# A change to a kernel

A Trainium2 kernel in raw Bass. Each change is traced through the code before it is run; then its result is given, and at the end why.

## The inputs

The reference program's inputs, by name, type and shape:

~~~text
x: float32 [6250, 128]
src: int32 [200000]
dst: int32 [200000]
L0_gnn_W1: float32 [256, 128]
L0_gnn_b1: float32 [128]
L0_gnn_W2: float32 [128, 1]
L0_gnn_b2: float32 [1]
L0_gnn_Wl: float32 [128, 128]
L0_gnn_bl: float32 [128]
L1_gnn_W1: float32 [128, 128]
L1_gnn_b1: float32 [128]
L1_gnn_R1: float32 [128, 128]
L1_gnn_W2: float32 [128, 128]
L1_gnn_b2: float32 [128]
L1_gnn_R2: float32 [128, 128]
~~~

## The kernel

This version passes the check below. Parts that the changes do not touch are left out, as marked.

~~~python
import numpy as np
from contextlib import ExitStack
import concourse.bass as bass
from concourse import mybir
from concourse.alu_op_type import AluOpType as ALU
F32 = mybir.dt.float32
# ... lines 7 to 12 stand in the diff
P = 128
NODES = 6250
EDGES = 200000
D = 128
TILES = -(-NODES // P)
NODES_PAD = TILES * P
LAST_ROWS = NODES - (TILES - 1) * P
PAD_NODE = NODES_PAD - 1
SUB = 8
CHUNKS = 2 * SUB * -(-EDGES // (P * 2 * SUB))
# ... lines 23 to 26 left out
assert FULL_PARTS == P - 1 and REST > 0 and PAD_NODE >= NODES
GROUP = 4
BLOCK = 64
NEAR = 32
LTILES = TILES + 1
SLOTS_MAX = EDGES + GROUP + EDGES // P + (GROUP + 1) * TILES + 2 * BLOCK
ZERO_ROW = NODES_PAD
TABLE_ROWS = NODES_PAD + P
BUCKETS = P
HEAD, TAIL = 4, 3
PASS = HEAD + TAIL
PASSES = TILES // PASS
assert PASSES * PASS == TILES
INFO = 4
PICK_AT = INFO + NEAR
# ... lines 42 to 54 stand in the diff
RCOLS = RANGE * P
assert RANGE * RANGES == TILES and BANK < RCOLS <= 2 * BANK and RANGE == PASS
CAP_BY_RANK = ((25, 16, 15, 14) + (13,) * 2 + (12,) * 3 + (11,) * 4 + (10,) * 5 + (9,) * 6 + (8,) * 6 + (7,) * 5
               + (6,) * 5 + (5,) * 4 + (4,) * 3 + (3, 2))
assert len(CAP_BY_RANK) == TILES
# ... lines 60 to 65 left out
assert max(CAP) <= NEAR
class Count:
    def __init__(self, eng, sem):
        self.eng, self.sem, self.base, self.n = eng, sem, 0, 0
    def of(self, eng):
        self.eng = eng
        return self
    def did(self, instruction):
        instruction.then_inc(self.sem, 1)
        self.n += 1
    def wait(self, but=0):
        self.eng.wait_ge(self.sem, self.base + (self.n - but))
def turn(eng, turns):
    eng.sem_inc(turns, 1)
def bc(ap, shape):
    return ap.to_broadcast(shape)
def gnn(nc, x_in, src_in, dst_in, w1_in, b1_in, w2_in, b2_in, wl_in, bl_in,
        gw1_in, gb1_in, gr1_in, gw2_in, gb2_in, gr2_in, out):
    def dram(name, shape, dt=F32):
        return nc.dram_tensor(name, shape, dt).ap()
# ... lines 86 to 93 stand in the diff
    chosen = dram("chosen", [RANGES, P, TILES, RCOLS], U8)
    slots = dram("slots", [P, SLOT_GROUPS * GROUP], I32)
    slot_tile = dram("slot_tile", [1, SLOT_GROUPS], I32)
# ... lines 97 to 104 stand in the diff
            def sb(name, shape, dt=F32):
                return ctx.enter_context(nc.sbuf_tensor(name + tag, shape, dt))
            def ps(name, shape, dt=F32):
                return ctx.enter_context(nc.psum_tensor(name + tag, shape, dt))
            def sem(name):
                return ctx.enter_context(nc.semaphore(name + tag))
            return sb, ps, sem
        sb, ps, sem = tensors(whole)
        turns = sem("turns")
# ... lines 114 to 120 stand in the diff
        ident_b = sb("ident_b", [P, P], BF16)
        above_b = sb("above_b", [P, P], BF16)
# ... lines 123 to 127 left out
        tile_ids = sb("tile_ids", [1, LTILES, BLOCK // GROUP], I32)
        iota_block = sb("iota_block", [P, BLOCK])
        one_up = sb("one_up", [P, 1])
        node = sb("node", [P, TILES])
        node_i = sb("node_i", [P, TILES], I32)
        degree = sb("degree", [P, TILES])
        rank = sb("rank", [P, TILES], I32)
# ... lines 135 to 137 left out
        row_info = sb("row_info", [P, LTILES, 4], I32)
        near = sb("near", [P, TILES, NEAR], I32)
        pick_of = sb("pick_of", [P, TILES, TILES], BF16)
        tile_info = sb("tile_info", [1, 4 * LTILES + 4], I32)
        G_OFF, N_BLOCKS, B_OFF, QUICK_OFF, BODIES, SLOW = (
            0, LTILES, 2 * LTILES, 3 * LTILES, 4 * LTILES, 4 * LTILES + 1)
        lists = ExitStack()
# ... lines 145 to 150 stand in the diff
            iota_i = sb("iota_i", [P, P], I32)
            iota_ci = sb("iota_ci", [P, 1], I32)
            iota_bi = sb("iota_bi", [P, BLOCK], I32)
            ends_i = [sb(f"ends_i{k}", [P, CHUNKS + SUB], I32) for k in range(2)]
# ... lines 155 to 158 left out
            digit_i = sb("digit_i", [P, CHUNKS + SUB], I32)
# ... lines 160 to 177 left out
            def _(sp):
# ... lines 179 to 184 left out
                                 ends[FULL_PARTS * CHUNKS:EDGES].rearrange("(p c) -> p c", p=1)
                                 ).then_inc(ends_loaded[k], 16)
# ... lines 187 to 192 stand in the diff
                pool.iota(iota_i[:, :], [[1, P]], base=0, channel_multiplier=0).then_inc(iota_made, 1)
                pool.iota(iota_ci[:, :], [[1, 1]], base=0, channel_multiplier=1).then_inc(iota_made, 1)
# ... lines 195 to 199 left out
            def _(dve):
                own = steps.of(dve)
# ... lines 202 to 204 left out
                own.did(dve.tensor_copy(iota_row[:, :], iota_i[:, :]))
                own.did(dve.tensor_copy(iota_col[:, :], iota_ci[:, :]))
                own.did(dve.tensor_copy(node[:, :], node_i[:, :]))
                own.did(dve.tensor_copy(iota_block[:, :], iota_bi[:, :]))
# ... lines 209 to 211 left out
                own.did(dve.tensor_copy(each_lo[:, :, :], bc(iota_row[:, :].unsqueeze(2), [P, P, SUB])))
                own.did(dve.tensor_scalar(each_hi[:, :, :], bc(iota_row[:, 0:TILES].unsqueeze(2), [P, TILES, SUB]),
                                          float(P), None, ALU.mult))
                own.did(dve.tensor_scalar(ident[:, :], iota_row[:, :], iota_col[:, :], None, ALU.is_equal))
                own.did(dve.tensor_scalar(ident_b[:, :], iota_row[:, :], iota_col[:, :], None, ALU.is_equal))
                own.did(dve.tensor_scalar(above_b[:, :], iota_row[:, :], iota_col[:, :], None, ALU.is_gt))
                own.did(dve.tensor_scalar(up_row[:, :], iota_row[:, :], 1.0, None, ALU.add))
                own.did(dve.tensor_scalar(one_up[:, :], iota_col[:, :], 1.0, None, ALU.add))
# ... lines 220 to 225 stand in the diff
                own.wait()
                own.did(dve.tensor_copy(lo_b[:, :], digit_i[:, :]))
                own.wait()
                own.did(dve.tensor_scalar(digit_i[:, :], ends_i[1][:, :], 7, None, ALU.arith_shift_right))
                own.wait()
                own.did(dve.tensor_scalar(hi_b[:, :], digit_i[:, :], float(P), None, ALU.mult))
                own.wait()
                dve.sem_inc(digits_made, 1)
                for b in range(SUBS):
                    p, cols = b % 2, slice(b * SUB, (b + 1) * SUB)
                    dve.wait_ge(hist_did, b + 1)
                    dve.tensor_tensor(one_lo[p][:, :, :], bc(lo_b[:, cols].unsqueeze(1), [P, P, SUB]),
                                      each_lo[:, :, :], ALU.is_equal)
                    dve.tensor_tensor(one_hi[p][:, :, :], bc(hi_b[:, cols].unsqueeze(1), [P, TILES, SUB]),
                                      each_hi[:, :, :], ALU.is_equal).then_inc(ones_made, 1)
                dve.wait_ge(hist_did, SUBS + 3)
                own.did(dve.tensor_copy(degree[:, :], hist[:, :]))
# ... lines 243 to 247 left out
                own.did(dve.tensor_tensor_scan(upto[:, :], bc(ones[:, 0:1], [P, TILES]), total[:, :],
                                               0.0, ALU.mult, ALU.add))
# ... lines 250 to 255 left out
            def _(pe):
# ... lines 257 to 270 left out
                pe.matmul(within[:, :], above[:, :], degree[:, :], start=True,
                          stop=True).then_inc(prefix_did, 1)
                pe.matmul(totals[:, :], ones[:, :], degree[:, :], start=True,
                          stop=True).then_inc(prefix_did, 1)
        HALVES = ((0, 0, HEAD), (1, HEAD, TAIL))
        def rstd_steps(dve, own, stats, mean, spread, rstd):
# ... lines 277 to 281 left out
            own.did(dve.tensor_scalar(mean[:, :], mean[:, :], 0.5, None, ALU.mult))
            own.did(dve.tensor_tensor(spread[:, :], spread[:, :], spread[:, :], ALU.mult))
            own.did(dve.tensor_scalar(rstd[:, :], rstd[:, :], 1.0 / D, 1e-5, ALU.mult, ALU.add))
            own.wait()
            own.did(dve.scalar_tensor_tensor(rstd[:, :], spread[:, :], 0.25, rstd[:, :], ALU.mult, ALU.add))
            own.wait()
        with nc.cleanup_on_exit(), ExitStack() as ctx:
# ... lines 289 to 311 stand in the diff
            b1 = sb("f_b1", [1, 2 * D])
            stats = sb("f_stats", [P, TILES, 6])
# ... lines 314 to 319 left out
            most_made = sem("n_most_made")
            most_spread = sem("n_most_spread")
# ... lines 322 to 330 stand in the diff
            h_made = sem("f_h_made")
            h_turned = [sem(f"f_h_turned{q}") for q in range(2)]
# ... lines 333 to 337 left out
            block = ctx.enter_context(nc.Block())
            @block.sync
# ... lines 340 to 352 stand in the diff
                    e, rows = i % 2, slice(i * RCOLS, (i + 1) * RCOLS)
# ... lines 354 to 356 left out
                                 node_a[e][:, :, :]).then_inc(ab_stored[e], 16)
# ... lines 358 to 371 stand in the diff
                for t in range(TILES):
                    pool.indirect_dma_start(fetched[:, t, :], None, nbrs,
                                            bass.IndirectOffsetOnAxis(record[:, t, 0:1], 0)
                                            ).then_inc(block_fetched[t // PASS], 16)
                for g in range(PASSES):
                    pool.wait_ge(block_fetched[g], PASS * 16)
            @block.scalar
            def _(act):
# ... lines 380 to 383 left out
                for i in range(PASSES):
                    for q, first, n in HALVES:
                        t = i * PASS + first
# ... lines 387 to 389 left out
                    for q, first, n in HALVES:
# ... lines 391 to 393 left out
                        act.copy(rows_of[:, i * PASS + first:i * PASS + first + n, OWN_B_AT:OWN_H_AT],
# ... lines 395 to 398 left out
            def _(pe):
                pe.wait_ge(w_loaded, 3 * 16)
                pe.wait_ge(h_made, 1)
                for i in range(PASSES):
                    for q, first, n in HALVES:
                        t = i * PASS + first
# ... lines 405 to 409 left out
                    for q, first, n in HALVES:
                        t = i * PASS + first
# ... lines 412 to 421 left out
                pe.matmul(all_most[:, :], bc(most[:, :], [P, P]), ident[:, :], start=True,
                          stop=True).then_inc(most_spread, 1)
            @block.vector
# ... lines 425 to 440 stand in the diff
                own.wait()
                own.did(dve.tensor_reduce(most[:, :], degree[:, :], AX.X, ALU.max))
                dve.wait_ge(x_loaded, 32)
# ... lines 444 to 449 left out
                own.did(dve.tensor_tensor(h[:, :, :], h[:, :, :], bc(mean[:, :].unsqueeze(2), [P, TILES, D]),
                                          ALU.subtract))
# ... lines 452 to 531 stand in the diff
                listed.wait()
                own.did(dve.tensor_reduce(most_load[:, :], load[:, :], AX.X, ALU.max))
                own.wait()
                own.did(dve.tensor_scalar(most_load[:, :], most_load[:, :], float(BLOCK - NEAR), None, ALU.add))
                own.wait()
# ... lines 537 to 556 stand in the diff
                own.did(dve.tensor_scalar(slow[:, :], slow[:, :], float(BLOCK), None, ALU.is_gt))
                own.wait()
                own.did(dve.tensor_scalar(fast[:, :], slow[:, :], -1.0, 1.0, ALU.mult, ALU.add))
                own.wait()
                picks_of = record[:, :, PICK_AT:OWN_B_AT]
                own.did(dve.tensor_scalar(picks_of, picks_of, fast[:, :], None, ALU.mult))
                own.did(dve.tensor_scalar(load[:, :], load[:, :], fast[:, :], None, ALU.mult))
                own.wait()
                own.did(dve.scalar_tensor_tensor(load[:, :], degree[:, :], slow[:, :], load[:, :],
                                                 ALU.mult, ALU.add))
                own.wait()
                own.did(dve.tensor_copy(record[:, :, 1], load[:, :]))
# ... lines 569 to 571 left out
        row_picks = osb("row_picks", [P, TILES, TILES], I32)
        with ExitStack() as ctx:
# ... lines 574 to 581 left out
            looked = [sb(f"k_looked{p}", [P, PASS, BUCKETS]) for p in range(2)]
# ... lines 583 to 587 left out
            counted = sem("k_counted")
# ... lines 589 to 597 left out
            def _(pool):
                pool.wait_ge(ranked, 1)
                for t in range(TILES):
                    pool.indirect_dma_start(meta, bass.IndirectOffsetOnAxis(rank[:, t:t + 1], 0),
                                            record[:, t, :], None).then_inc(recorded, 16)
                pool.wait_ge(recorded, TILES * 16)
            @block.sync
            def _(sp):
                sp.wait_ge(recorded, TILES * 16)
                for a in range(RANGES):
                    of_a = slice(a * RANGE, (a + 1) * RANGE)
                    sp.dma_start(row_info[:, of_a, :], by_rank[a, :, :, 0:INFO]).then_inc(info_loaded, 16)
                    sp.dma_start(near[:, of_a, :], by_rank[a, :, :, INFO:INFO + NEAR]).then_inc(info_loaded, 16)
# ... lines 611 to 614 left out
            def _(pe):
# ... lines 616 to 618 left out
                last.then_inc(counted, 1)
                pe.wait_ge(totals_made, 1)
                pe.matmul(higher[:, :], below[:, :], total[:, :], start=True, stop=True).then_inc(counted, 1)
# ... lines 622 to 631 left out
            def _(dve):
# ... lines 633 to 635 left out
                full = [P, TILES, BUCKETS]
# ... lines 637 to 640 left out
                dve.wait_ge(counted, 1)
# ... lines 642 to 649 left out
                dve.wait_ge(counted, 2)
# ... lines 651 to 655 left out
                for i in range(PASSES):
                    dve.wait_ge(ranks_spread, i + 1)
                    tiles, seen = slice(i * PASS, (i + 1) * PASS), looked[i % 2]
# ... lines 659 to 668 left out
        with ExitStack() as ctx:
# ... lines 670 to 693 left out
            def _(sp):
                for q in range(2):
                    sp.wait_ge(tile_copied[q], PASSES)
# ... lines 697 to 786 left out
        with ExitStack() as ctx:
# ... lines 788 to 791 left out
            fetched = sb("l_fetched", [P, BLOCK], I32)
            valid = sb("l_valid", [P, BLOCK])
# ... lines 794 to 797 left out
            block_fetched = sem("l_block_fetched")
# ... lines 799 to 809 left out
            def _(dve):
                def body(t, blocks, before):
# ... lines 812 to 815 left out
                    with dve.Fori(0, blocks) as b:
# ... lines 817 to 823 left out
                        dve.tensor_scalar(at[:, :], at[:, :], float(BLOCK), None, ALU.add).then_inc(v_did, 1)
                        dve.tensor_scalar(valid[:, :], iota_block[:, :], left[:, :], None,
                                          ALU.is_lt).then_inc(v_did, 1)
# ... lines 827 to 829 left out
                        dve.wait_ge(block_fetched, n * 16 + 16)
                        dve.scalar_tensor_tensor(shifted[:, :], fetched[:, :], float(-ZERO_ROW), valid[:, :],
                                                 ALU.add, ALU.mult).then_inc(v_did, 1)
# ... lines 833 to 843 left out
            def _(pool):
                def body(t, blocks, before):
                    with pool.Fori(0, blocks) as b:
# ... lines 847 to 850 left out
                        pool.indirect_dma_start(fetched[:, :], None, nbrs,
                                                bass.IndirectOffsetOnAxis(where[:, 0:1], 0)
                                                ).then_inc(block_fetched, 16)
# ... lines 854 to 912 left out
        with nc.cleanup_on_exit(), ExitStack() as ctx:
# ... lines 914 to 947 left out
            own_loaded = [sem(f"a_own_loaded{a}") for a in range(RANGES)]
# ... lines 949 to 981 left out
            def _(sp):
# ... lines 983 to 1002 left out
                def load_own(a):
                    sp.dma_start(own_b[:, a * RANGE:(a + 1) * RANGE, :], rows_by_rank[a, :, :, OWN_B_AT:OWN_H_AT]
                                 ).then_inc(own_loaded[a], 16)
# ... lines 1006 to 1012 left out
                sp.dma_start(w2_row[:, :], bc(w2_in.rearrange("k o -> o k"), [P, D])).then_inc(w_loaded, 16)
                sp.dma_start(b2[:, :], bc(b2_in.rearrange("(o n) -> o n", o=1), [P, 1])).then_inc(w_loaded, 16)
# ... lines 1015 to 1129 left out
            def _(pe):
                def turn_own(a, h, first, count):
                    pe.wait_ge(own_loaded[a], 16)
# ... lines 1133 to 1201 left out
            def _(dve):
# ... lines 1203 to 1208 left out
                def compare(n):
# ... lines 1210 to 1214 left out
                    dve.tensor_scalar(choice[m % 3][:, s, :], pick_row[n % A_PICKS][:, :], one_up[:, :], None,
                                      ALU.is_equal, saturate=False).then_inc(choice_made, 1)
# ... lines 1217 to 1268 left out
                def weigh_tile(u):
                    at, size = A_PLACES[u][0], CAP[u]
                    full, mine = [P, size, D], ring[:, at:at + size, :]
                    dve.wait_ge(landed[u % A_FLOWS], A_LANDED[u])
                    if u % RANGE == 0:
                        dve.wait_ge(own_loaded[u // RANGE], 16)
# ... lines 1275 to 1279 left out
                    dve.tensor_reduce(value[:, FIRST[u]:FIRST[u] + size], mine, AX.X, ALU.add).then_inc(logit_made, 1)
# ... lines 1281 to 1321 left out
                with dve.Fori(0, bodies) as j:
# ... lines 1323 to 1329 left out
                    full = [P, GROUP, D]
                    dve.tensor_tensor(far_rows[:, :, :], far_rows[:, :, :], bc(own_b[:, bass.ds(tile, 1), :], full),
                                      ALU.add).then_inc(far_did, 1)
                    dve.tensor_tensor(far_cell[:, :], far_slots[:, :],
                                      bc(row_at[:, bass.ds(tile, 1)], [P, GROUP]), ALU.bitwise_or
# ... lines 1335 to 1337 left out
                    dve.scalar_tensor_tensor(far_rows[:, :, :], far_rows[:, :, :], 0.0,
                                             bc(w2_row[:, :].unsqueeze(1), full), ALU.max, ALU.mult
# ... lines 1340 to 1342 left out
                    dve.tensor_reduce(far_logit[:, :], far_rows[:, :, :], AX.X, ALU.add).then_inc(far_did, 1)
# ... lines 1344 to 1349 left out
        M_RING = 8
        SCALED = 6
# ... lines 1352 to 1358 stand in the diff
            return k // TILES * len(PILED) + sum(u <= k % TILES for u in PILED)
        with ExitStack() as ctx:
# ... lines 1361 to 1364 left out
            mass = [sb(f"b_mass{e}", [P, RANGE, P]) for e in range(M_RING)]
# ... lines 1366 to 1373 stand in the diff
            wl = sb("b_wl", [P, D])
# ... lines 1375 to 1390 left out
            x_clear = sem("b_x_clear")
# ... lines 1392 to 1401 left out
            rows_stored = [sem(f"b_rows_stored{e}") for e in range(2)]
# ... lines 1403 to 1408 left out
            def wait_stored(eng, e, times):
                eng.wait_ge(stored[e], times * 16)
                eng.wait_ge(rows_stored[e], times * ROWS_STORED)
            @block.sync
            def _(sp):
                sp.dma_start(wl[:, :], wl_in).then_inc(w_loaded, 16)
                sp.dma_start(bl[:, :], bl_in.rearrange("(o n) -> o n", o=1)).then_inc(w_loaded, 16)
                def load_fin(cb):
# ... lines 1417 to 1421 left out
                    if cb < RANGES - 1:
                        sp.dma_start(x[e][:, :, :], x_in[cb * RCOLS:(cb + 1) * RCOLS, :].rearrange(
                            "(t p) f -> p t f", p=P)).then_inc(fin_loaded[e], 16)
                    else:
                        sp.wait_ge(x_clear, 1)
                        first = cb * RCOLS
                        sp.dma_start(x[e][:, 0:RANGE - 1, :], x_in[first:(TILES - 1) * P, :].rearrange(
                            "(t p) f -> p t f", p=P)).then_inc(fin_loaded[e], 16)
                        sp.dma_start(x[e][0:LAST_ROWS, RANGE - 1, :], x_in[(TILES - 1) * P:NODES, :]
                                     ).then_inc(fin_loaded[e], 16)
                def store_fin(cb):
                    e, rows = cb % 2, slice(cb * RCOLS, (cb + 1) * RCOLS)
                    sp.wait_ge(h1_made, cb + 1)
                    sp.dma_start(table1[0][rows, :].rearrange("(t p) f -> p t f", p=P), h1[e][:, :, :]
                                 ).then_inc(stored[e], 16)
                for a in range(RANGES):
                    sp.dma_start(h_row[:, a * RANGE:(a + 1) * RANGE, :], rows_by_rank[a, :, :, OWN_H_AT:RECORD]
# ... lines 1439 to 1447 left out
            def _(pool):
                def store_rows(cb, c):
# ... lines 1450 to 1457 stand in the diff
                    pool.wait_ge(rest_weighed, k + 1)
                    pool.dma_start(flat[e], masks[u * P:(u + 1) * P, cb * RCOLS:(cb + 1) * RCOLS],
# ... lines 1460 to 1464 left out
                for e in range(2):
                    pool.wait_ge(rows_stored[e], (RANGES + 1 - e) // 2 * ROWS_STORED)
            @block.scalar
            def _(act):
                def finish(cb):
# ... lines 1470 to 1472 left out
                    act.activation(h1[cb % 2][:, :, :], h1[cb % 2][:, :, :], ACT.Relu).then_inc(h1_made, 1)
# ... lines 1474 to 1528 left out
            def _(dve):
                own = Count(dve, b_did)
                def heat(k):
                    cb, u, e = k // TILES, k % TILES, k % 3
                    full, first = [P, SCALED, P], cb * RANGE
                    if k >= 3:
                        dve.wait_ge(weighed_made, k - 2)
                    dve.tensor_tensor(onehot[e][:, :, :],
                                      bc(pick_of[:, u, first:first + SCALED].unsqueeze(2), full),
                                      bc(up_row[:, :].unsqueeze(1), full), ALU.is_equal).then_inc(hot, 1)
# ... lines 1539 to 1576 left out
                def join(cb):
# ... lines 1578 to 1596 left out
                    dve.tensor_tensor(h1[e][:, :, :], h1[e][:, :, :], bc(rstd[:, :].unsqueeze(2), [P, RANGE, D]),
                                      ALU.mult).then_inc(centred, 1)
# ... lines 1599 to 1601 left out
                for k in range(BLOCKS + AHEAD):
# ... lines 1603 to 1615 left out
                    if cb == RANGES - 1 and u == TILES // 2 - 2:
                        wait_stored(dve, last, (RANGES - 1) // 2)
                        dve.memset(x[last][:, RANGE - 1, :], 0.0).then_inc(x_clear, 1)
# ... lines 1619 to 1636 left out
        with ExitStack() as ctx:
# ... lines 1638 to 1646 left out
            own_rows = [sb(f"c_own_rows{e}", [P, RANGE, D]) for e in range(2)]
# ... lines 1648 to 1661 left out
            own_loaded = [sem(f"c_own_loaded{e}") for e in range(2)]
# ... lines 1663 to 1700 left out
            def _(sp):
# ... lines 1702 to 1718 left out
                def load_source(layer, c):
# ... lines 1720 to 1722 left out
                    sp.dma_start(source[i % 2][:, :, :],
# ... lines 1724 to 1737 stand in the diff
                        load_choice(first + c)
# ... lines 1739 to 1756 left out
            def _(pool):
                def node_of(u):
                    return bass.IndirectOffsetOnAxis(row_info[:, u, 2:3], 0)
                def gather_tile(layer, u):
# ... lines 1761 to 1764 left out
                    for j in range(CAP[u]):
                        pool.indirect_dma_start(ring[:, at + j, :], None, table1[layer % 2],
# ... lines 1767 to 1856 left out
            def _(pe):
                def turn_own(i):
                    a, (h, first, count) = i // 2, HALVES[i % 2]
                    pe.wait_ge(own_loaded[a % 2], (a // 2 + 1) * 16)
# ... lines 1861 to 1942 left out
            def _(dve):
# ... lines 1944 to 1974 left out
                def join_far(layer, a, h, first, count):
                    no, tiles = range_no(layer, a), slice(first, first + count)
# ... lines 1977 to 1988 left out
                def add_own(layer, a, h, first, count):
# ... lines 1990 to 1992 left out
                    if h == 0:
                        dve.wait_ge(own_loaded[e], ((RANGES + a) // 2 + 1) * 16)
                        dve.wait_ge(stored[no % 2], stored_count(no - 2))
                    dve.tensor_tensor(new[no % 2][:, first:first + count, :], turned[:, 0:count, :],
                                      own_rows[e][:, first:first + count, :], ALU.add).then_inc(new_made, 1)
# ... lines 1998 to 2078 left out
~~~

## The check

Each version is built for the chip and then run in the instruction-level simulator with its race detector on. The run must end, and the outputs must be finite and agree with the reference within bounds. A version can fail by a data race, a semaphore race, a deadlock, NaN or inf, wrong values, a read of memory that it has not written, or a refusal by the build. The simulator fills memory that was never written with NaN and refuses most reads of bytes that still belong to an earlier tile.

## Change 1, to the kernel above

~~~diff
--- before.py
+++ after.py
@@ -7,6 +7,7 @@
 BF16 = mybir.dt.bfloat16
 I32 = mybir.dt.int32
 U8 = mybir.dt.uint8
+I16 = mybir.dt.int16
 F8 = mybir.dt.float8e4
 ACT = mybir.ActivationFunctionType
 AX = mybir.AxisListType
@@ -42,13 +43,16 @@
 OWN_B_AT = PICK_AT + TILES
 OWN_H_AT = OWN_B_AT + D
 RECORD = OWN_H_AT + D
+NO_CODE = (1 << 13) - 1
+assert NO_CODE // P > TILES
 PITCH_BITS = 13
 PITCH = 1 << PITCH_BITS
 assert PITCH > ZERO_ROW + BLOCK
 SPARE_GROUP = SLOTS_MAX // GROUP + 1
 SLOT_GROUPS = SPARE_GROUP + BLOCK // GROUP
-ROUNDS = BLOCK // 8
 NEAR_ROUNDS = NEAR // 8
+PICK_ROUNDS = -(-TILES // 8)
+CLEARS, EARLY_CLEARS, CLEARS_AHEAD = 4 * TILES, 96, 4
 BANK = 512
 RANGES = 7
 RANGE = TILES // RANGES
@@ -86,8 +90,7 @@
     table_a = dram("table_a", [TABLE_ROWS, D])
     h0_t = dram("h0_t", [P, NODES_PAD])
     table1 = [dram(f"table1_{m}", [TABLE_ROWS, D]) for m in range(2)]
-    own_x = dram("own_x", [NODES_PAD, D])
-    own_h = dram("own_h", [NODES_PAD, D])
+    own_xh = dram("own_xh", [NODES_PAD, 2 * D])
     nbrs = dram("nbrs", [EDGES_PAD, 1], I32)
     meta = dram("meta", [NODES_PAD, RECORD], I32)
     picks = dram("picks", [TILES, NODES_PAD], BF16)
@@ -97,8 +100,7 @@
     masks = dram("masks", [NODES_PAD, PITCH])
     mask_cells = masks.rearrange("r (c o) -> (r c) o", o=1)
     by_rank = meta.rearrange("(b a p) c -> a p b c", p=P, a=RANGES)
-    x_by_rank = own_x.rearrange("(b a p) f -> a p b f", p=P, a=RANGES)
-    h_by_rank = own_h.rearrange("(b a p) f -> a p b f", p=P, a=RANGES)
+    xh_by_rank = own_xh.rearrange("(b a p) f -> a p b f", p=P, a=RANGES)
     rows_by_rank = meta.bitcast(F32).rearrange("(b a p) c -> a p b c", p=P, a=RANGES)
     with ExitStack() as whole:
         def tensors(ctx, tag=""):
@@ -114,7 +116,10 @@
         steps = Count(nc.vector, sem("v_steps"))
         iota_made = sem("iota_made")
         w_loaded = sem("w_loaded")
-        cells_cleared = sem("cells_cleared")
+        cells_cleared = [sem(f"cells_cleared{e}") for e in range(CLEARS_AHEAD)]
+        x_clear = sem("f_x_clear")
+        x_loaded = sem("f_x_loaded")
+        zeros_made = sem("n_zeros_made")
         iota_col = sb("iota_col", [P, 1])
         iota_row = sb("iota_row", [P, P])
         ident = sb("ident", [P, P])
@@ -145,6 +150,13 @@
         lsb, _, _ = tensors(lists)
         record = lsb("record", [P, TILES, RECORD], I32)
         load = lsb("load", [P, TILES])
+        zeros = lsb("n_zeros", [P, NODES_PAD // 4])
+        rows_of = record[:, :, :].bitcast(F32)
+        h = rows_of[:, :, OWN_H_AT:RECORD]
+        def clear_cells(sp, i):
+            u, c = i // 4, i % 4
+            sp.dma_start(masks[u * P:(u + 1) * P, c * (NODES_PAD // 4):(c + 1) * (NODES_PAD // 4)],
+                         zeros[:, :]).then_inc(cells_cleared[i % CLEARS_AHEAD], 16)
         with nc.cleanup_on_exit(), ExitStack() as ctx:
             sb, ps, _ = tensors(ctx)
             sem = nc.alloc_semaphore
@@ -187,6 +199,16 @@
                 sp.wait_ge(ends_loaded[0], 32)
                 sp.dma_start(nbrs.rearrange("(p c) o -> p (c o)", p=P),
                              ends_i[0][:, 0:CHUNKS]).then_inc(nbrs_copied, 16)
+                sp.dma_start(h[:, 0:TILES - 1, :],
+                             x_in[0:(TILES - 1) * P, :].rearrange("(t p) f -> p t f", p=P)
+                             ).then_inc(x_loaded, 16)
+                sp.wait_ge(x_clear, 1)
+                sp.dma_start(h[0:LAST_ROWS, TILES - 1, :], x_in[(TILES - 1) * P:NODES, :]).then_inc(x_loaded, 16)
+                sp.wait_ge(zeros_made, 1)
+                for i in range(EARLY_CLEARS):
+                    if i >= CLEARS_AHEAD:
+                        sp.wait_ge(cells_cleared[i % CLEARS_AHEAD], i // CLEARS_AHEAD * 16)
+                    clear_cells(sp, i)
                 sp.wait_ge(nbrs_copied, 16)
             @block.gpsimd
             def _(pool):
@@ -220,6 +242,8 @@
                 own.did(dve.memset(ones_b[:, :], 1.0))
                 own.did(dve.tensor_scalar(below[:, :], iota_row[:, :], iota_col[:, :], None, ALU.is_lt))
                 own.did(dve.tensor_scalar(above[:, :], iota_row[:, :], iota_col[:, :], None, ALU.is_gt))
+                dve.memset(h[:, TILES - 1, :], 0.0).then_inc(x_clear, 1)
+                dve.memset(zeros[:, :], 0.0).then_inc(zeros_made, 1)
                 dve.wait_ge(ends_loaded[1], 32)
                 own.wait()
                 own.did(dve.tensor_scalar(digit_i[:, :], ends_i[1][:, :], P - 1, None, ALU.bitwise_and))
@@ -289,23 +313,22 @@
             sb, ps, _ = tensors(ctx)
             sem = nc.alloc_semaphore
             fetched = sb("n_fetched", [P, TILES, BLOCK], I32)
-            valid = [sb(f"n_valid{e}", [P, BLOCK]) for e in range(2)]
-            work = [[[sb(f"n_work{e}{m}{p}", [P, BLOCK]) for p in range(2)] for m in range(2)] for e in range(2)]
-            top = [[sb(f"n_top{e}{m}", [P, BLOCK]) for m in range(2)] for e in range(2)]
-            digit_i = [sb(f"n_digit_i{e}", [P, BLOCK], I32) for e in range(2)]
-            masked_i = [sb(f"n_masked_i{e}", [P, BLOCK], I32) for e in range(2)]
-            again = [sb(f"n_again{e}", [P, BLOCK]) for e in range(2)]
+            valid = [sb(f"n_valid{e}", [P, PASS, BLOCK]) for e in range(2)]
+            listed_up = sb("n_listed", [P, TILES, BLOCK])
+            code = sb("n_code", [P, TILES, BLOCK], I16)
+            seen = [sb(f"n_seen{m}", [P, TILES, BLOCK >> m], I16) for m in range(4)]
+            least = sb("n_least", [P, TILES, TILES], I16)
+            lo_up = sb("n_lo_up", [P, TILES, TILES])
+            is_picked = sb("n_is_picked", [P, TILES, TILES], BF16)
+            picked = sb("n_picked", [P, TILES, 8 * PICK_ROUNDS])
+            work = [[sb(f"n_work{e}{p}", [P, BLOCK]) for p in range(2)] for e in range(2)]
+            top = [sb(f"n_top{e}", [P, NEAR]) for e in range(2)]
+            counted = [sb(f"n_counted{e}", [P, BLOCK]) for e in range(2)]
             empty = [sb(f"n_empty{e}", [P, NEAR]) for e in range(2)]
-            counted = [sb(f"n_counted{e}", [P, BLOCK]) for e in range(2)]
-            hi_of = sb("n_hi_of", [P, TILES, BLOCK], BF16)
-            lo_of = sb("n_lo_of", [P, TILES, BLOCK], BF16)
-            here = [sb(f"n_here{m}", [P, TILES, BLOCK >> max(m - 1, 0)], BF16) for m in range(4)]
             real = sb("n_real", [P, TILES])
             most = sb("n_most", [P, 1])
             most_load = sb("n_most_load", [P, 1])
-            zeros = sb("n_zeros", [P, NODES_PAD // 4])
-            rows_of = record[:, :, :].bitcast(F32)
-            h = rows_of[:, :, OWN_H_AT:RECORD]
+            first_of_tile = sb("n_first_of_tile", [P, TILES])
             h_t = sb("f_h_t", [P, NODES_PAD])
             node_a = [sb(f"f_node_a{q}", [P, RANGE, D]) for q in range(2)]
             w1 = sb("f_w1", [P, 2 * D])
@@ -322,9 +345,6 @@
             starts_made = sem("n_starts_made")
             block_fetched = [sem(f"n_block_fetched{g}") for g in range(PASSES)]
             list_did = sem("n_list_did")
-            zeros_made = sem("n_zeros_made")
-            x_clear = sem("f_x_clear")
-            x_loaded = sem("f_x_loaded")
             var_made = sem("f_var_made")
             std_made = sem("f_std_made")
             centred = sem("f_centred")
@@ -340,13 +360,8 @@
             def _(sp):
                 sp.dma_start(w1[:, 0:D], w1_in[0:D, :]).then_inc(w_loaded, 16)
                 sp.dma_start(w1[:, D:2 * D], w1_in[D:2 * D, :]).then_inc(w_loaded, 16)
-                sp.dma_start(h[:, 0:TILES - 1, :],
-                             x_in[0:(TILES - 1) * P, :].rearrange("(t p) f -> p t f", p=P)
-                             ).then_inc(x_loaded, 16)
                 sp.wait_ge(x_clear, 2)
-                sp.dma_start(h[0:LAST_ROWS, TILES - 1, :], x_in[(TILES - 1) * P:NODES, :]).then_inc(x_loaded, 16)
                 sp.dma_start(b1[0:1, 0:D], b1_in.rearrange("(o n) -> o n", o=1)).then_inc(w_loaded, 16)
-                sp.wait_ge(zeros_made, 1)
                 for rows in (table_a, table1[0], table1[1]):
                     sp.dma_start(rows[NODES_PAD:TABLE_ROWS, :], zeros[:, 0:D]).then_inc(stored, 16)
                 for i in range(PASSES):
@@ -358,14 +373,13 @@
                 for q in range(2):
                     sp.wait_ge(h_copied[q], PASSES)
                 sp.dma_start(h0_t[:, :], h_t[:, :]).then_inc(stored, 16)
-                for u in range(TILES):
-                    for c in range(4):
-                        sp.dma_start(masks[u * P:(u + 1) * P, c * (NODES_PAD // 4):(c + 1) * (NODES_PAD // 4)],
-                                     zeros[:, :]).then_inc(cells_cleared, 16)
+                for i in range(EARLY_CLEARS, CLEARS):
+                    clear_cells(sp, i)
                 sp.wait_ge(stored, 4 * 16)
                 for e in range(2):
                     sp.wait_ge(ab_stored[e], (PASSES + 1 - e) // 2 * 16)
-                sp.wait_ge(cells_cleared, 4 * TILES * 16)
+                for e in range(CLEARS_AHEAD):
+                    sp.wait_ge(cells_cleared[e], CLEARS // CLEARS_AHEAD * 16)
             @block.gpsimd
             def _(pool):
                 pool.wait_ge(starts_made, 1)
@@ -425,16 +439,13 @@
             def _(dve):
                 own = steps.of(dve)
                 listed = Count(dve, list_did)
-                dve.memset(h[:, TILES - 1, :], 0.0).then_inc(x_clear, 1)
                 dve.memset(b1[:, :], 0.0).then_inc(x_clear, 1)
-                dve.memset(zeros[:, :], 0.0).then_inc(zeros_made, 1)
                 own.did(dve.tensor_scalar(real[:, :], node[:, :], float(NODES), None, ALU.is_lt))
                 own.did(dve.tensor_copy(record[:, :, 0], start[:, :]))
                 own.did(dve.tensor_copy(record[:, :, 2], node_i[:, :]))
                 own.did(dve.memset(record[:, :, 3], 0))
                 own.did(dve.memset(row_info[:, :, :], 0))
-                for e in range(2):
-                    own.did(dve.memset(again[e][:, 0:1], 0.0))
+                own.did(dve.memset(picked[:, :, :], 0.0))
                 own.wait()
                 dve.sem_inc(starts_made, 1)
                 own.did(dve.tensor_tensor(degree[:, :], degree[:, :], real[:, :], ALU.mult))
@@ -452,80 +463,93 @@
                 own.wait()
                 dve.tensor_tensor(h[:, :, :], h[:, :, :], bc(rstd[:, :].unsqueeze(2), [P, TILES, D]),
                                   ALU.mult).then_inc(centred, 1)
-                def find(e, m, r, but):
-                    listed.wait(but)
-                    listed.did(dve.max(top[e][m][:, 8 * r:8 * r + 8], work[e][m][r % 2][:, :]))
-                def remove(e, m, r, but):
-                    listed.wait(but)
-                    listed.did(dve.match_replace(work[e][m][1 - r % 2][:, :], top[e][m][:, 8 * r:8 * r + 8],
-                                                 work[e][m][r % 2][:, :], 0.0))
-                def list_begin(t, n, but):
+                def encode(g):
+                    e, tiles, full = g % 2, slice(g * PASS, (g + 1) * PASS), [P, PASS, BLOCK]
+                    dve.wait_ge(block_fetched[g], PASS * 16)
+                    own.did(dve.tensor_tensor(valid[e][:, :, :], bc(iota_block[:, :].unsqueeze(1), full),
+                                              bc(degree[:, tiles].unsqueeze(2), full), ALU.is_lt))
+                    own.wait()
+                    own.did(dve.scalar_tensor_tensor(listed_up[:, tiles, :], fetched[:, tiles, :], 1.0,
+                                                     valid[e][:, :, :], ALU.add, ALU.mult))
+                    own.wait()
+                    own.did(dve.tensor_scalar(code[:, tiles, :], listed_up[:, tiles, :], -1.0, None, ALU.add))
+                    own.wait()
+                    own.did(dve.tensor_scalar(code[:, tiles, :], code[:, tiles, :], NO_CODE, P - 1,
+                                              ALU.bitwise_and, ALU.bitwise_xor))
+                def pick(s):
+                    if s:
+                        listed.wait()
+                    listed.did(dve.tensor_scalar(seen[0][:, :, :], code[:, :, :], s * P, None, ALU.bitwise_xor))
+                    for m in range(3):
+                        width = BLOCK >> (m + 1)
+                        listed.wait()
+                        listed.did(dve.tensor_tensor(seen[m + 1][:, :, :], seen[m][:, :, 0:width],
+                                                     seen[m][:, :, width:2 * width], ALU.min))
+                    listed.wait()
+                    listed.did(dve.tensor_reduce(least[:, s, :], seen[3][:, :, :], AX.X, ALU.min))
+                def note_picks():
+                    own.did(dve.tensor_scalar(lo_up[:, :, :], least[:, :, :], -1.0, float(P), ALU.mult, ALU.add))
+                    own.wait()
+                    own.did(dve.tensor_scalar(record[:, :, PICK_AT:OWN_B_AT].rearrange("p t s -> p s t"),
+                                              lo_up[:, :, :], 0.0, None, ALU.max))
+                    own.did(dve.tensor_scalar(is_picked[:, :, :], lo_up[:, :, :], 0.0, None, ALU.is_gt))
+                    own.did(dve.tensor_tensor(lo_up[:, :, :], lo_up[:, :, :],
+                                              bc(first_of_tile[:, :].unsqueeze(2), [P, TILES, TILES]), ALU.add))
+                    own.wait()
+                    own.did(dve.tensor_tensor(picked[:, :, 0:TILES].rearrange("p t s -> p s t"), lo_up[:, :, :],
+                                              is_picked[:, :, :], ALU.mult))
+                    own.wait()
+                def drop_picks(t, r, but):
                     e = t % 2
-                    if n or t >= 2:
+                    if r or t >= 2:
                         listed.wait(but)
-                    if n == 0:
-                        listed.did(dve.tensor_scalar(valid[e][:, :], iota_block[:, :], degree[:, t:t + 1], None,
-                                                     ALU.is_lt))
-                    else:
-                        listed.did(dve.scalar_tensor_tensor(work[e][0][0][:, :], fetched[:, t, :], 1.0, valid[e][:, :],
-                                                            ALU.add, ALU.mult))
-                def list_split(t, n, but):
+                    listed.did(dve.match_replace(work[e][r % 2][:, :], picked[:, t, 8 * r:8 * r + 8],
+                                                 work[e][1 - r % 2][:, :] if r else listed_up[:, t, :], 0.0))
+                FIRST_WORK = (PICK_ROUNDS - 1) % 2
+                def count_left(t, but):
                     e = t % 2
                     listed.wait(but)
-                    if n == 0:
-                        listed.did(dve.tensor_scalar(digit_i[e][:, :], top[e][0][:, :], -1.0, None, ALU.add))
-                    elif n == 1:
-                        listed.did(dve.tensor_scalar(masked_i[e][:, :], digit_i[e][:, :], P - 1, None,
-                                                     ALU.bitwise_and))
-                    elif n == 2:
-                        listed.did(dve.tensor_scalar(digit_i[e][:, :], digit_i[e][:, :], 7, None,
-                                                     ALU.arith_shift_right))
-                    elif n == 3:
-                        listed.did(dve.tensor_tensor(again[e][:, 1:BLOCK], digit_i[e][:, 1:BLOCK],
-                                                     digit_i[e][:, 0:BLOCK - 1], ALU.is_equal))
-                    elif n == 4:
-                        listed.did(dve.tensor_tensor(work[e][1][0][:, :], again[e][:, :], top[e][0][:, :], ALU.mult))
-                    elif n == 5:
-                        listed.did(dve.tensor_scalar(lo_of[:, t, :], masked_i[e][:, :], 1.0, None, ALU.add))
-                    elif n == 6:
-                        listed.did(dve.tensor_copy(hi_of[:, t, :], digit_i[e][:, :]))
-                    else:
-                        listed.did(dve.tensor_scalar(counted[e][:, :], work[e][1][0][:, :], 0.0, 0.0, ALU.is_gt,
-                                                     ALU.add, accum_out=load[:, t:t + 1]))
+                    listed.did(dve.tensor_scalar(counted[e][:, :], work[e][FIRST_WORK][:, :], 0.0, 0.0, ALU.is_gt,
+                                                 ALU.add, accum_out=load[:, t:t + 1]))
+                def find(t, r, but):
+                    listed.wait(but)
+                    listed.did(dve.max(top[t % 2][:, 8 * r:8 * r + 8], work[t % 2][(FIRST_WORK + r) % 2][:, :]))
+                def remove(t, r, but):
+                    e, of = t % 2, (FIRST_WORK + r) % 2
+                    listed.wait(but)
+                    listed.did(dve.match_replace(work[e][1 - of][:, :], top[e][:, 8 * r:8 * r + 8],
+                                                 work[e][of][:, :], 0.0))
                 def list_end(t, n, but):
                     e = t % 2
                     listed.wait(but)
                     if n == 0:
-                        listed.did(dve.tensor_scalar(empty[e][:, :], top[e][1][:, 0:NEAR], 0.0, float(ZERO_ROW + 1),
+                        listed.did(dve.tensor_scalar(empty[e][:, :], top[e][:, :], 0.0, float(ZERO_ROW + 1),
                                                      ALU.is_equal, ALU.mult))
                     else:
-                        listed.did(dve.scalar_tensor_tensor(record[:, t, INFO:INFO + NEAR], top[e][1][:, 0:NEAR],
+                        listed.did(dve.scalar_tensor_tensor(record[:, t, INFO:INFO + NEAR], top[e][:, :],
                                                             -1.0, empty[e][:, :], ALU.add, ALU.add))
-                own.wait()
+                own.did(dve.tensor_scalar(first_of_tile[:, :], iota_row[:, 0:TILES], float(P), None, ALU.mult))
+                for g in range(PASSES):
+                    encode(g)
+                own.wait()
+                for s in range(TILES):
+                    pick(s)
+                listed.wait()
+                note_picks()
                 for pair in range(0, TILES, 2):
                     both = range(pair, min(pair + 2, TILES))
-                    dve.wait_ge(block_fetched[both[-1] // PASS], PASS * 16)
-                    if pair // PASS < both[-1] // PASS:
-                        dve.wait_ge(block_fetched[pair // PASS], PASS * 16)
                     but = len(both) - 1
-                    for n in range(2):
+                    for r in range(PICK_ROUNDS):
                         for t in both:
-                            list_begin(t, n, but)
-                    for r in range(ROUNDS):
-                        for t in both:
-                            find(t % 2, 0, r, but)
-                        if r < ROUNDS - 1:
-                            for t in both:
-                                remove(t % 2, 0, r, but)
-                    for n in range(8):
-                        for t in both:
-                            list_split(t, n, but)
+                            drop_picks(t, r, but)
+                    for t in both:
+                        count_left(t, but)
                     for r in range(NEAR_ROUNDS):
                         for t in both:
-                            find(t % 2, 1, r, but)
+                            find(t, r, but)
                         if r < NEAR_ROUNDS - 1:
                             for t in both:
-                                remove(t % 2, 1, r, but)
+                                remove(t, r, but)
                     for n in range(2):
                         for t in both:
                             list_end(t, n, but)
@@ -537,20 +561,6 @@
                 own.did(dve.tensor_tensor(most[:, :], most[:, :], most_load[:, :], ALU.max))
                 own.wait()
                 dve.sem_inc(most_made, 1)
-                for s in range(TILES):
-                    listed.wait()
-                    listed.did(dve.tensor_scalar(here[0][:, :, :], hi_of[:, :, :], iota_row[:, s:s + 1],
-                                                 None, ALU.is_equal))
-                    listed.wait()
-                    listed.did(dve.tensor_tensor(here[1][:, :, :], here[0][:, :, :], lo_of[:, :, :], ALU.mult))
-                    for m in range(1, 3):
-                        width = BLOCK >> m
-                        listed.wait()
-                        listed.did(dve.tensor_tensor(here[m + 1][:, :, :], here[m][:, :, 0:width],
-                                                     here[m][:, :, width:2 * width], ALU.max))
-                    listed.wait()
-                    listed.did(dve.tensor_reduce(record[:, :, PICK_AT + s], here[3][:, :, :], AX.X, ALU.max))
-                listed.wait()
                 dve.wait_ge(most_spread, 1)
                 own.did(dve.tensor_reduce(slow[:, :], all_most[:, :], AX.X, ALU.max))
                 own.wait()
@@ -1352,7 +1362,7 @@
         AHEAD = 4
         FIN_AT = (3, 5, 8, 14)
         ROWS_AT = 24
-        ROWS_STORED = 16 * 2 * RANGE
+        ROWS_STORED = 16 * RANGE
         PILED = tuple(u for u in range(TILES) if u % 3 != 2)
         STRAIGHT = tuple(u for u in range(TILES) if u not in PILED)
         def piled_by(k):
@@ -1366,8 +1376,9 @@
             flat = [mass[e][:, :, :].rearrange("p c m -> p (c m)") for e in range(M_RING)]
             pile = [sb(f"b_pile{e}", [P, RCOLS]) for e in range(2)]
             h_t = [sb(f"b_h_t{e}", [P, RCOLS]) for e in range(2)]
-            x = [sb(f"b_x{e}", [P, RANGE, D]) for e in range(2)]
-            h1 = [sb(f"b_h1{e}", [P, RANGE, D]) for e in range(2)]
+            xh = [sb(f"b_xh{e}", [P, RANGE, 2 * D]) for e in range(2)]
+            x = [xh[e][:, :, 0:D] for e in range(2)]
+            h1 = [xh[e][:, :, D:2 * D] for e in range(2)]
             per_mask = sb("b_per_mask", [P, RCOLS])
             half = sb("b_half", [P, RCOLS])
             emb_t = sb("b_emb_t", [P, RCOLS])
@@ -1450,8 +1461,7 @@
                     e = cb % 2
                     pool.wait_ge(h1_made, cb + 1)
                     by_rank_of = bass.IndirectOffsetOnAxis(rank[:, cb * RANGE + c:cb * RANGE + c + 1], 0)
-                    pool.indirect_dma_start(own_h, by_rank_of, h1[e][:, c, :], None).then_inc(rows_stored[e], 16)
-                    pool.indirect_dma_start(own_x, by_rank_of, x[e][:, c, :], None).then_inc(rows_stored[e], 16)
+                    pool.indirect_dma_start(own_xh, by_rank_of, xh[e][:, c, :], None).then_inc(rows_stored[e], 16)
                 for k in range(BLOCKS):
                     cb, u, e = k // TILES, k % TILES, k % M_RING
                     pool.wait_ge(weighed_made, k + 1)
@@ -1724,14 +1734,15 @@
                                  table1[layer % 2][c * CHUNK * P:(c + 1) * CHUNK * P, :].rearrange(
                                      "(t p) f -> p t f", p=P)).then_inc(source_loaded[i % 2], 16)
                 def load_own(layer, a):
-                    no, from_rows = (a, h_by_rank) if layer == 0 else (RANGES + a, x_by_rank)
+                    no, first = (a, D) if layer == 0 else (RANGES + a, 0)
                     if layer == 0 and a >= 2:
                         sp.wait_ge(own_turned, 2 * (a - 1))
                     if layer:
                         sp.wait_ge(own_turned, 2 * RANGES)
                         if a >= 2:
                             sp.wait_ge(new_made, 2 * (range_no(layer, a) - 1))
-                    sp.dma_start(own_rows[no % 2][:, :, :], from_rows[a, :, :, :]).then_inc(own_loaded[no % 2], 16)
+                    sp.dma_start(own_rows[no % 2][:, :, :], xh_by_rank[a, :, :, first:first + D]
+                                 ).then_inc(own_loaded[no % 2], 16)
                 for layer in range(LAYERS):
                     first = layer * RANGES * CHUNKS_OF
                     for c in range(3):
~~~

### Trace

1. Hunks in order.
 - I16, NO_CODE = 8191, PICK_ROUNDS = 7, CLEARS = 196, EARLY_CLEARS = 96 and CLEARS_AHEAD = 4 appear; ROUNDS goes.
 - `own_x` and `own_h` become `own_xh` [6272, 256], with one by-rank view.
 - `cells_cleared` becomes four semaphores; `x_clear`, `x_loaded` and `zeros_made` move to the whole scope.
 - `zeros`, `rows_of` and `h` move to the `lists` scope, with `clear_cells`.
 - The first block's SP now loads x and issues 96 clears; its DVE does the two memsets.
 - The second block has new buffers, 100 later clears and a new pick search (`encode`, `pick`, `note_picks`, `drop_picks`, `count_left`); the old `here` loop goes.
 - ROWS_STORED halves, x and h1 become halves of `xh`, and one row store replaces two.
 - `load_own` reads column halves of `xh_by_rank`.

2. Early clears. At i=4 SP waits `cells_cleared[0] >= 16`, met only by clear 0. At i=50 it waits index 2 for 192, after clears 2, 6, ..., 46, which are twelve. At i=95 it waits index 3 for 368, after 23 clears. Each semaphore has one DMA in flight at each such wait, so the DMA page's warning about in-flight DMAs sharing a count does not bite. Clears 96..195 have no intermediate wait; the last wait is 49*16 = 784, the full total of 196/4 clears.

3. Moved semaphores. `x_clear` gets 1 from the h memset in block one and a second from `b1` in block two. SP waits 1, then 2. `x_loaded` gets two DMAs, and DVE waits for 32, the whole sum. The second block's table stores read `zeros` without a wait, but the same SP already passed `sp.wait_ge(zeros_made, 1)`. DVE's memsets precede `dve.wait_ge(ends_loaded[1], 32)`, so SP's `x_clear` wait closes no cycle. The DMA of h covers tiles 0..47 and the memset tile 48, which are disjoint.

4. Space in the second block.
 - New set: fetched 12544, valid 3584, listed_up 12544, code 6272, seen 11760, least 4802, lo_up 9604, is_picked 4802, picked 10976, and work, top, counted, empty and first_of_tile 2244, in all 79132.
 - h_t 25088, node_a 7168, w1, b1 and stats 3224.
 - `lists`: record 66836, load 196, zeros 6272.
 - The printed whole-scope tensors come to about 18.3 KB, and the left-out lines there and at 314 to 319 probably add about 3 KB.
 - The sum is near 209.5 KB against about 212,800 bytes. It appears to fit; the left-out names keep it from being exact.

5. Encoding. For a valid neighbour n = 128*hi + lo, `code` is n & 8191 ^ 127 = 128*hi + (127-lo). An empty place is -1, giving 8191 ^ 127 = 8064, whose high part is 63. XOR with `s * P` puts entries of tile s in 0..127 and all others at 128 or more; 63 ^ 48 = 15, so an empty place never matches. The values are below 2^13 and therefore exact in the VectorE's fp32 minimum. `least` gives 127-lo for the greatest lo, so `lo_up = P - least` is lo+1, the old record value. The minimum folds 64 to 32, 16 and 8, then reduces. An int16 output of a minimum loses nothing; whether the builder objects to it, the Trainium skill does not say.

6. Waits in `encode` and `pick`. The first reads of `fetched` follow `dve.wait_ge(block_fetched[g], PASS * 16)`. Each of valid, listed_up and code is followed by `own.wait()`. `valid[e]` is reused at g+2, after the wait that completed its reader. In `pick`, every reduction stage waits on `listed`; the next s starts with `listed.wait()`. These are ordered.

7. `note_picks`, line by line. `lo_up` is written, then `own.wait()`. Next come the record write, which reads `lo_up[:, :, :]`, and `is_picked`, which reads `lo_up[:, :, :]`. The third instruction is `own.did(dve.tensor_tensor(lo_up[:, :, :], lo_up[:, :, :], bc(first_of_tile...` and writes `lo_up` in place. No `own.wait()` stands between the two readers and this writer; the next wait comes after it. `own.did` only increments. Does anything else order them? It is one engine queue, with no semaphore between. Raw Bass here gets no automatic waits.

8. Does queue order close that? The Trainium skill's Vector engine page says the next op ordinarily does not start until the pipe empties, but calls this a start-to-start gap and no visibility fence, and what it measures as stale is a read after a write. For a write after a read it gives no explicit guarantee. The surrounding code takes care here: in block one `lo_b` is copied from `digit_i`, then `own.wait()`, then `digit_i` is overwritten from `ends_i[1]`. That wait serves only the overwrite of bytes just read. By that discipline the write of `lo_up` is unordered against the reads of the record write and of `is_picked`. On silicon the values would probably survive, since each element is read before a later op writes it; a detector that asks for a semaphore would report it.

9. Dropping picks. `picked` holds 128s+lo+1, the `listed_up` value, or a zero; columns 49..55 are zero from the memset. `match_replace` with a zero key changes only zeros to zeros. Rounds 0..6 alternate and end in `work[e][0]`, and FIRST_WORK = 0. With `but=1` for a pair, drop(0,1) waits through drop(0,0); tile 48 is alone with `but=0`. Pair 2 begins after list_end of the same parity. `top`, `counted` and `empty` follow the same chain. Duplicates leave one copy in the list, as before. No fault here.

10. The xh hunks. One store per c gives 7*16 = 112 = ROWS_STORED per range; Pool's end wait for e=0 is 4*112, for ranges 0, 2, 4 and 6. x is columns 0:128 and h1 128:256; `load_own` reads D for layer 0 (h) and 0 later (x), which agrees. The load waits at lines 1417 to 1421 are left out.

11. Weighing. Counts, values and the xh layout close. The removed waits have replacements. Space is tight but seems to fit. The open place is the in-place add to `lo_up` with two unfinished readers and no `own.wait()`, met on every schedule if same-engine overwrites are checked. The forecast is a data race there, with moderate confidence because in-order issue may be accepted.

Verdict before the run: it fails with a data race (chance of passing: 45 in 100).

### Result

The version passed the check. It also gave the right result on a Trainium2 chip.

## Why change 1 passed

A near version failed with a semaphore race:

~~~text
SemaphoreRace: SP (I-68) waits for semaphore $104 cells_cleared >= 16, which can be met by SP (I-63) (incremented it to 16) and also by SP (I-66) (incremented it to 64): on hardware the wait may pass after either.
~~~

From that version to this one:

~~~diff
--- before.py
+++ after.py
@@ -117,5 +117,5 @@
         iota_made = sem("iota_made")
         w_loaded = sem("w_loaded")
-        cells_cleared = sem("cells_cleared")
+        cells_cleared = [sem(f"cells_cleared{e}") for e in range(CLEARS_AHEAD)]
         x_clear = sem("f_x_clear")
         x_loaded = sem("f_x_loaded")
@@ -157,5 +157,5 @@
             u, c = i // 4, i % 4
             sp.dma_start(masks[u * P:(u + 1) * P, c * (NODES_PAD // 4):(c + 1) * (NODES_PAD // 4)],
-                         zeros[:, :]).then_inc(cells_cleared, 16)
+                         zeros[:, :]).then_inc(cells_cleared[i % CLEARS_AHEAD], 16)
         with nc.cleanup_on_exit(), ExitStack() as ctx:
             sb, ps, _ = tensors(ctx)
@@ -208,5 +208,5 @@
                 for i in range(EARLY_CLEARS):
                     if i >= CLEARS_AHEAD:
-                        sp.wait_ge(cells_cleared, (i - CLEARS_AHEAD + 1) * 16)
+                        sp.wait_ge(cells_cleared[i % CLEARS_AHEAD], i // CLEARS_AHEAD * 16)
                     clear_cells(sp, i)
                 sp.wait_ge(nbrs_copied, 16)
@@ -379,5 +379,6 @@
                 for e in range(2):
                     sp.wait_ge(ab_stored[e], (PASSES + 1 - e) // 2 * 16)
-                sp.wait_ge(cells_cleared, CLEARS * 16)
+                for e in range(CLEARS_AHEAD):
+                    sp.wait_ge(cells_cleared[e], CLEARS // CLEARS_AHEAD * 16)
             @block.gpsimd
             def _(pool):
~~~

The place most likely to break is the throttle on the early clears. Four `clear_cells` DMAs are in flight before the first wait. The near version counted them all on one `cells_cleared`, and its wait at i=4 asked for 16. The message says the wait of I-68 can be met by I-63, which brought the count to 16, and also by I-66, which brought it to 64. These are likely clears 0 and 3.

The message says that the wait may pass after either DMA, and the Trainium skill's DMA page gives the reason: a DMA's 16 increments come from engines that finish independently. With several DMAs on one semaphore, 16 therefore does not show that clear 0 has landed.

The line that keeps it right is `.then_inc(cells_cleared[i % CLEARS_AHEAD], 16)`, with its wait `sp.wait_ge(cells_cleared[i % CLEARS_AHEAD], i // CLEARS_AHEAD * 16)`. At i=4 the wait is on index 0, where only clear 0 has been issued. At i=95 it is on index 3 for 368, exactly clears 3, 7, ..., 91, which are 23.

Clears 96 to 195 have no intermediate wait. The closing waits ask for 49*16 = 784 on each semaphore, the full sum. The kernel before the change put all clears on one semaphore, but its only printed wait on it was for the full sum of all 196 clears, `4 * TILES * 16`. The near version on a chip: not run.

The trace in hindsight. Step 7 only reports, rightly, that no wait stands there; steps 8 and 11 went wrong. They treated the in-place `lo_up[:, :, :]` add after two readers as a likely race. Both readers and the writer are VectorE instructions on one queue, and the hazard is a write after a read. Step 8 itself noted that the skill's measured same-engine hazard is a read after a write. The skill's PSUM page also calls the VectorE queue strict FIFO, though it gives no explicit guarantee for overwrites. The `own.wait()` before `digit_i` is overwritten from `ends_i[1]` was taken to settle the case of the in-place add to `lo_up`, which itself reads the view that it overwrites. The simulator accepted this order, and the chip run gave the right result.

Printed code gave no line that settles, for this in-place add, the condition on which step 11 rested its forecast, "if same-engine overwrites are checked".

Step 2 did find the real risk and closed it with the right counts. Step 4's new set leaves out `real`, `most` and `most_load`, 204 bytes together, which changes nothing.

To carry over. When a change throttles several DMAs in flight by a running count, check that every intermediate wait is on a semaphore holding only the increments it needs. Do not count a write after a read on one in-order VectorE queue as a race merely because nearby code waits there, where the writer itself reads exactly the same view as the earlier readers and overwrites it in place, as the add to `lo_up` does.
